# A change to a kernel

A Trainium2 kernel in raw Bass. Each change is traced through the code before it is run; then its result is given, and at the end why.

## The inputs

The reference program's inputs, by name, type and shape:

~~~text
x: float32 [8, 128, 256]
ctx_2048: float32 [8, 128, 256]
mask_BxS2_bk0: bool [8, 128]
L0_xattn_W_qkv: float32 [768, 256]
L0_xattn_W_o: float32 [256, 256]
L0_xattn_beta_q: float32 []
L0_xattn_beta_k: float32 []
L0_xattn_gate: float32 []
L0_xattn_log_tau: float32 []
L0_ffn_gate_w: float32 [256, 8]
L0_ffn_w1: float32 [8, 256, 128]
L0_ffn_b1: float32 [8, 128]
L0_ffn_w2: float32 [8, 128, 256]
L0_ffn_b2: float32 [8, 256]
L0_ffn_shared_w1: float32 [256, 256]
L0_ffn_shared_b1: float32 [256]
L0_ffn_shared_w2: float32 [256, 256]
L0_ffn_shared_b2: float32 [256]
L1_xattn_Wq: float32 [256, 256]
L1_xattn_Wk: float32 [256, 256]
L1_xattn_Wv: float32 [256, 256]
L1_ffn_gate_w: float32 [8, 256]
L1_ffn_w1: float32 [8, 256, 176]
L1_ffn_w3: float32 [8, 256, 176]
L1_ffn_w2: float32 [8, 176, 256]
L1_ffn_sw1: float32 [256, 352]
L1_ffn_sw3: float32 [256, 352]
L1_ffn_sw2: float32 [352, 256]
L2_ffn_router_w: float32 [64, 256]
L2_ffn_gate_up_proj: float32 [64, 128, 256]
L2_ffn_down_proj: float32 [64, 256, 64]
L2_ffn_shared_gate_w: float32 [64, 256]
L2_ffn_shared_up_w: float32 [64, 256]
L2_ffn_shared_down_w: float32 [256, 64]
L2_ffn_shared_expert_gate_w: float32 [1, 256]
L3_xattn_Wh: float32 [2, 128, 128]
L3_xattn_wg_w: float32 [256, 256]
L3_xattn_wo_w: float32 [256, 256]
L3_xattn_gn_gamma: float32 [256]
L3_xattn_gn_beta: float32 [256]
L3_ffn_w_gate: float32 [256, 8]
L3_ffn_w_gate_up: float32 [8, 256, 256]
L3_ffn_w_down: float32 [8, 128, 256]
L3_ffn_w_sh_gate_up: float32 [256, 1024]
L3_ffn_w_sh_down: float32 [512, 256]
~~~

## The kernel

This version passes the check below. Parts that the changes do not touch are left out, as marked.

~~~python
from contextlib import ExitStack
import concourse.bass as bass
from concourse import mybir
F32 = mybir.dt.float32
F32R = mybir.dt.float32r
F16 = mybir.dt.float16
BF16 = mybir.dt.bfloat16
I32 = mybir.dt.int32
U8 = mybir.dt.uint8
ALU = mybir.AluOpType
ACT = mybir.ActivationFunctionType
AX = mybir.AxisListType
P = 128
D = 256
K = D // P
B = 8
T = B * P
PAIRS = B // 2
HALF = T // 2
# ... lines 20 to 24 left out
HD1 = D // HEADS1
# ... lines 26 to 49 left out
_at = len(SMALL) * K * D
for _f in FFN:
    GATE_AT.append(_at)
    _at += K * _f.gate_rows
# ... lines 54 to 62 stand in the diff
    first, second = K * D, 4 * K * D
    return [(ld_s, s_part[:, 0:first], sraw[:, 0:first]),
            (ld_c, c_part[:, 0, :], craw[:, 0, :]), (ld_c, c_part[:, 1, :], craw[:, 1, :]),
            (ld_s, s_part[:, first:second], sraw[:, first:second]),
            (ld_s, s_part[:, second:WHT_AT], sraw[:, second:WHT_AT])]
def program(nc, x_in, ctx_t, ctx_n, mask_in, small_in, coef_in, b2_in, gamma_in, beta_in,
            decay_in, ident_in, w_in, gates, out, blocks=8):
    with ExitStack() as ctx:
        def sb(name, shape, dt=F32):
            return ctx.enter_context(nc.sbuf_tensor(name, shape, dt))
        def sem(name):
            return ctx.enter_context(nc.semaphore(name))
# ... lines 75 to 77 left out
        ch = sb("ch", [P, K, T], F32R)
        cl = sb("cl", [P, K, T], F32R)
        mk_h = sb("mk_h", [P, 2, T], F32R)
        mk_l = sb("mk_l", [P, 2, T], F32R)
        vw = sb("vw", [P, 2, B, P])
# ... lines 83 to 88 left out
        sw_h = sb("sw_h", [P, WHT_AT], F32R)
        sw_l = sb("sw_l", [P, WHT_AT], F32R)
# ... lines 91 to 122 left out
        craw = early.enter_context(nc.sbuf_tensor("craw", [P, K, T], F32))
        sraw = early.enter_context(nc.sbuf_tensor("sraw", [P, SMALL_W], F32))
# ... lines 125 to 165 left out
        sq = sb1("sq", [P, 2, D])
        ss = sb1("ss", [P, 4, HEADS1])
# ... lines 168 to 170 left out
        qf = sb1("qf", [P, 4, D])
# ... lines 172 to 174 left out
        qst = sb1("qst", [P, 4, GROUPS1, P], F16)
        e1 = sb1("e1", [P, 4, HALF])
        eh = sb1("eh", [P, 4, HALF], F16)
        el = sb1("el", [P, 4, HALF], F16)
        o3 = sb1("o3", [P, 2, 16, HD1])
        oy = sb1("oy", [P, 2, 16, HD1])
        r3 = sb1("r3", [P, 2, 16])
        one.close()
        ps = ctx.enter_context(nc.psum_tensor("ps", [P, 8, 512], F32))
        ps16 = ps[:, :, :].bitcast(F16)
        ld_x, ld_c, ld_s, ld_m, ld_n = sem("ld_x"), sem("ld_c"), sem("ld_s"), sem("ld_m"), sem("ld_n")
        w_loaded = [sem("w_loaded0"), sem("w_loaded1")]
        g_loaded = [sem("g_loaded0"), sem("g_loaded1")]
        g_stored, stored = sem("g_stored"), sem("stored")
        const_ready = sem("const_ready")
        dve_step = sem("dve_step")
        ld_i = sem("ld_i")
        split_hi, split_lo, small_lo = sem("split_hi"), sem("split_lo"), sem("small_lo")
        pre_ps, pre_hi, pre_lo = sem("pre_ps"), sem("pre_hi"), sem("pre_lo")
        mv_ready, rstd_ready = sem("mv_ready"), sem("rstd_ready")
        xn_ready, xt_ps, xh_ready, xl_ready = sem("xn_ready"), sem("xt_ps"), sem("xh_ready"), sem("xl_ready")
        coef_exp = sem("coef_exp")
        sc_ps, sc_read, negm_ready, ex_ready = sem("sc_ps"), sem("sc_read"), sem("negm_ready"), sem("ex_ready")
        ep_ready, ept_ps, ept_ready = sem("ep_ready"), sem("ept_ps"), sem("ept_ready")
        y_ps, x_added = sem("y_ps"), sem("x_added")
        up_ps, s_ready, sg_ready, t_ready = sem("up_ps"), sem("s_ready"), sem("sg_ready"), sem("t_ready")
        th_ready, tl_ready, dn_ps = sem("th_ready"), sem("tl_ready"), sem("dn_ps")
        wup_hi, wup_lo, wdn_hi, wdn_lo = sem("wup_hi"), sem("wup_lo"), sem("wdn_hi"), sem("wdn_lo")
        lt_ps, lt_ready, lg_ps = sem("lt_ps"), sem("lt_ready"), sem("lg_ps")
        ld_ready, le_ready, gw_ready = sem("ld_ready"), sem("le_ready"), sem("gw_ready")
        gt_ps, gt_ready = sem("gt_ps"), sem("gt_ready")
        qk_ps, qk_sq, ss_read = sem("qk_ps"), sem("qk_sq"), sem("ss_read")
        qn_ready, st_hi, st_lo = sem("qn_ready"), sem("st_hi"), sem("st_lo")
        qt_ps, qt_ready = sem("qt_ps"), sem("qt_ready")
# ... lines 209 to 215 stand in the diff
        def small(n, k):
            return slice((n * K + k) * D, (n * K + k + 1) * D)
        def key_bank(z):
            return (2, 3)[z % 2] if z < 4 else (1, 3)[z % 2]
        def gate_cols(n, k):
            return slice(GATE_AT[n] + k * FFN[n].gate_rows, GATE_AT[n] + (k + 1) * FFN[n].gate_rows)
        LAYERS = [n for n in range(4) if 2 * n + 1 < blocks]
        CHUNKS = sum(FFN[n].chunks for n in LAYERS)
        def norms_before(block):
            return PAIRS * (block + (1 if block > 6 else 0))
# ... lines 226 to 257 left out
        def _(sp):
# ... lines 259 to 268 left out
            def load(n, c, i):
# ... lines 270 to 272 left out
                if i is None:
                    src = w_in[n][c]
                else:
                    src = w_in[n][bass.ds(2 * i + c, 1), :, :].rearrange("o p c -> (o p) c")
# ... lines 277 to 285 left out
        def _(pool):
            pool.memset(mhalf[:, :], -0.5).then_inc(const_ready, 1)
            pool.wait_ge(const_ready, 1)
            def power(block, p):
                r = PAIRS * block + p
                pool.wait_ge(mv_ready, r + 1)
                pool.tensor_tensor(rstd[:, r % 2, :], var_eps[:, r % 2, :], mhalf[:, 0:2],
                                   ALU.pow).then_inc(rstd_ready, 1)
            def norm(block):
                for p in range(PAIRS):
                    power(block, p)
# ... lines 297 to 301 left out
            def stack_low(z):
                pool.wait_ge(st_hi, z + 1)
                for r in (1, 3):
                    last = pool.tensor_tensor(stk[:, z % 2, :, r, :], qf[:, z % 4, :].rearrange("p (n d) -> p n d", d=HD1),
                                              stk[:, z % 2, :, 0, :], ALU.subtract)
                last.then_inc(st_lo, 1)
            def gate(n, c, i):
# ... lines 309 to 313 left out
                for h in range(2):
                    pool.wait_ge(s_ready, after(i, 2 * g + h + 1, 4))
                    pool.wait_ge(t_ready, after(i, 2 * (g - 1) + h + 1, 4))
                    pool.tensor_tensor(sg[:, h, :], s_act[:, h, :], gb[:, slot, h * HALF:(h + 1) * HALF],
                                       ALU.mult).then_inc(sg_ready, 1)
# ... lines 319 to 322 left out
            for n in (3, 4):
                _, dst, src = SPLITS(ld_c, ld_s, craw, sraw, cl, sw_l)[n]
                hi = SPLITS(ld_c, ld_s, craw, sraw, ch, sw_h)[n][1]
                pool.wait_ge(split_hi, n + 1)
                pool.tensor_tensor(dst, src, hi.bitcast(F32), ALU.subtract).then_inc(small_lo, 1)
            for p in range(PAIRS):
                if p and blocks > 1:
                    power(1, p - 1)
                for b in (2 * p, 2 * p + 1):
                    third(b)
                if p == PAIRS - 1 and blocks > 1:
                    power(1, p)
                if p % 2:
                    for z in range(2 * p - 2, 2 * p + 2):
# ... lines 337 to 350 stand in the diff
            if blocks > 5:
                norm(5)
                every_chunk(pool, 2, gate)
            if blocks > 6:
                norm(6)
                pool.wait_ge(mv3_ready, 1)
                pool.tensor_tensor(rs3[:, :], ve3[:, :], mhalf[:, :], ALU.pow).then_inc(rs3_ready, 1)
                for b in range(B):
# ... lines 359 to 361 left out
                    pool.tensor_tensor(yb[:, b % 2, :], ya[:, b % 2, :], gam[:, :], ALU.mult).then_inc(yb_ready, 1)
# ... lines 363 to 366 left out
        def _(pe):
            def product(dst, lhs, rhs, start=True, stop=True):
                last = None
                for k in range(K):
                    (ah, al), (bh, bl) = lhs(k), rhs(k)
                    for m, (a, b_) in enumerate(((ah, bh), (ah, bl), (al, bh))):
                        last = pe.matmul(dst, a, b_, start=start and k == 0 and m == 0,
                                         stop=stop and k == K - 1 and m == 2, skip_group_check=True)
                return last
            def x_tile(b):
                return lambda k: (xs[:, k, b, 0, :], xs[:, k, b, 1, :])
# ... lines 378 to 383 left out
            def weight(n, at_=0, size=D):
                def of(k):
                    a = (n * K + k) * D + at_
                    return sw_h[:, a:a + size], sw_l[:, a:a + size]
                return of
            def turn(q, bank):
                pe.wait_ge(xn_ready, q + 1)
                for k in range(K):
                    for t in range(2):
                        at_ = k * D + t * P
                        last = pe.transpose(ps[:, bank, at_:at_ + P], xn[:, (2 * q + t) % 4, k * P:(k + 1) * P], ident[:, :])
                last.then_inc(xt_ps, 1)
            def norm(block):
                for p in range(PAIRS):
                    turn(norms_before(block) + p, 4 + p)
            def keys0():
                for j in range(2):
                    for h in range(2):
                        pe.wait_ge(split_lo, 3)
                        product(ps[:, 2 * j + h, :], weight(0, j * P, P), ctx_cols(h * HALF, HALF)).then_inc(pre_ps, 1)
            def values0():
                pe.wait_ge(small_lo, 1)
                for p in range(PAIRS):
                    for t in range(2):
                        last = product(ps[:, 4 + p, t * D:(t + 1) * D], ctx_tile(2 * p + t), weight(1))
                    last.then_inc(pre_ps, 1)
                pe.wait_ge(pre_hi, 5)
                for h in range(2):
# ... lines 412 to 421 stand in the diff
                    part = stk[:, z % 2, 4 * g:4 * g + 4, :, :].rearrange("p j r d -> p (j r d)")
                    last = pe.transpose(ps16[:, bank, g * P:(g + 1) * P], part, ident16[:, :])
                last.then_inc(qt_ps, 1)
            def keys_values(b):
                if b % 4 >= 2:
                    pe.wait_ge(qk_sq, b - 1)
                    pe.wait_ge(r1_ready, b - 1)
                elif b >= 4:
                    pe.wait_ge(qt_ready, b - 1)
                product(ps[:, 2 + b % 2, 0:D], ctx_tile(b), weight(2)).then_inc(qk_ps, 1)
                product(ps[:, 2 + b % 2, D:2 * D], ctx_tile(b), weight(3)).then_inc(v_ps, 1)
            def key_stacks(z):
                if z % 4 < 2:
                    pe.wait_ge(qk_sq, z + 3)
                    pe.wait_ge(r1_ready, z + 3)
# ... lines 437 to 443 stand in the diff
                        for m, (a, b_) in enumerate(parts):
# ... lines 445 to 462 stand in the diff
                pe.wait_ge(pre_lo, 4)
                def scores(p):
                    for b in (2 * p, 2 * p + 1):
                        pe.wait_ge(xl_ready, p + 1)
                        if b >= 2:
                            pe.wait_ge(sc_read, b - 1)
                        product(ps[:, b % 2, 0:D], x_tile(b),
                                lambda k: (mk_h[:, k, p * D:(p + 1) * D], mk_l[:, k, p * D:(p + 1) * D])).then_inc(sc_ps, 1)
                scores(0)
                pe.wait_ge(xl_ready, PAIRS)
# ... lines 473 to 477 left out
                for p in range(PAIRS):
# ... lines 479 to 483 left out
                    pe.wait_ge(pre_hi, 8)
# ... lines 485 to 503 left out
            def attend2():
                nb = norms_before(4)
# ... lines 506 to 539 left out
            def down(n, c, i):
# ... lines 541 to 544 left out
                for b in range(B):
                    if b % 4 == 0:
                        pe.wait_ge(tl_ready, after(i, 2 * g + b // 4 + 1, 4))
                    dst = ps[:, 4 + b // 2, (b % 2) * D:(b % 2 + 1) * D]
                    t = slice(b * P, (b + 1) * P)
                    parts = ((th, wdn_h), (th, wdn_l), (tl, wdn_h))
                    for m, (a, w) in enumerate(parts):
                        last = pe.matmul(dst, a[:, g % 2, t], w[:, g % 2, :],
                                         start=c == 0 and i is None and b % 2 == 0 and m == 0,
                                         stop=c == f.chunks - 1 and m == 2, skip_group_check=True)
                    if c == f.chunks - 1 and b in (1, 3, 5):
                        last.then_inc(y_ps, 1)
# ... lines 557 to 566 stand in the diff
                    pe.wait_ge(lt_ready, 2 * n + h + 1)
                    for t in range(4):
                        last = pe.transpose(ps[:, 5 + 2 * h, t * LP:t * LP + f.gate_rows],
                                            lgt[0:f.gate_rows, h, t * P:(t + 1) * P],
# ... lines 571 to 602 left out
            def scores1(u):
                b, s, j = u // 8, (u // 4) % 2, u % 4
                if j == 0:
                    pe.wait_ge(qt_ready, B + b + 1)
                if u >= 4:
                    pe.wait_ge(e1_ready, u - 3)
                r = slice(32 * j, 32 * j + 32)
                for g in range(4):
                    last = pe.matmul(ps[:, j, g * P:(g + 1) * P], kst[r, b, 4 * s + g, :], qst[r, b % 4, 4 * s + g, :],
                                     start=True, stop=True)
                last.then_inc(s1_ps, 1)
            def mix1(u):
                b, s, j = u // 8, (u // 4) % 2, u % 4
                pe.wait_ge(el_ready, u + 1)
                if j == 0 and b:
                    pe.wait_ge(o1_read, 2 * b + s - 1)
                for g in range(4):
                    head = 4 * (4 * s + g) + j
                    at_ = (head - 16 * s) * VW
                    for m, e in enumerate((eh, el)):
                        last = pe.matmul(ps[:, 4 + s, at_:at_ + VW], e[:, j, g * P:(g + 1) * P], vp[:, b, head, :],
# ... lines 624 to 652 stand in the diff
                for b in range(B):
                    pe.wait_ge(xl_ready, nb + b // 2 + 1)
                    for h in range(2):
                        for m, w in enumerate((mk_h, mk_l)):
# ... lines 657 to 661 left out
                for b in range(B):
                    if b >= 2:
                        pe.wait_ge(wr_ready, b - 1)
                    product(ps[:, 2 + b % 2, 0:D], x_tile(b), weight(5)).then_inc(wg_ps, 1)
# ... lines 666 to 671 left out
                for p in range(PAIRS):
                    q = nb + PAIRS + p
                    if p >= 2:
                        pe.wait_ge(xl_ready, q - 1)
# ... lines 676 to 698 left out
        def _(act):
            def high(q, p, bank):
                act.wait_ge(xt_ps, q + 1)
                act.activation(xs[:, :, 2 * p:2 * p + 2, 0, :],
                               ps[:, bank, :].rearrange("p (k t c) -> p k t c", k=K, t=2), ACT.Copy).then_inc(xh_ready, 1)
            def norm(block):
                for p in range(PAIRS):
                    high(norms_before(block) + p, p, 4 + p)
# ... lines 707 to 718 left out
            def gate_rows_load(n, c, i):
# ... lines 720 to 726 left out
                for r, size, e in segments(n, c):
                    if i is None:
                        src = gates[n][e:e + 1, :]
                    else:
                        src = gates[n][bass.ds((4 if n == 2 else 2) * i + e, 1), :]
# ... lines 732 to 742 left out
            def chunk(n, c, i):
# ... lines 744 to 753 left out
                    split_down(*nxt, i)
                for h in range(2):
                    act.wait_ge(t_ready, after(i, 2 * g + h + 1, 4))
# ... lines 757 to 764 stand in the diff
                if n == 0:
                    stack_high(4)
                    stack_high(5)
                split_up(n, 1, None)
                for h in range(2):
                    act.wait_ge(ld_ready, 2 * n + h + 1)
                    if f.gate_rows > f.experts:
                        act.activation(le[:, h, :, f.experts:f.gate_rows], lg[:, h, :, f.experts:f.gate_rows], ACT.Exp, scale=-1.0)
                    act.activation(le[:, h, :, 0:f.experts], le[:, h, :, 0:f.experts], ACT.Exp).then_inc(le_ready, 1)
# ... lines 774 to 779 left out
                for h in range(2):
                    act.wait_ge(gt_ps, 2 * n + h + 1)
                    act.activation(gt[0:f.gate_rows, h * HALF:(h + 1) * HALF], ps[0:f.gate_rows, 4 + 2 * h, :],
                                   ACT.Copy).then_inc(gt_ready, 1)
# ... lines 784 to 825 left out
            def attend2():
                norm(4)
                for i in range(B + 1):
# ... lines 829 to 834 left out
                    if i >= 1:
# ... lines 836 to 838 left out
                        act.activation(ept[:, z % 2, :], ps[:, 2 + z % 2, 0:P], ACT.Copy).then_inc(ept_ready, 1)
            def raw(z, src):
                act.wait_ge(qk_ps, z + 1)
                if z >= 4:
                    act.wait_ge(st_lo, z - 3)
                act.activation(qf[:, z % 4, :], src, ACT.Copy)
                if z >= 2:
                    act.wait_ge(ss_read, z - 1)
                act.activation(sq[:, z % 2, :], src, ACT.Square).then_inc(qk_sq, 1)
            def stack_high(z):
                act.wait_ge(qn_ready, z + 1)
                if z >= 2:
                    act.wait_ge(qt_ps, z - 1)
                for r in ((0, 2) if z < B else (0, 1)):
                    last = act.activation(stk[:, z % 2, :, r, :], qf[:, z % 4, :].rearrange("p (n d) -> p n d", d=HD1), ACT.Copy)
                last.then_inc(st_hi, 1)
            def stack_out(z, src, dst):
                act.wait_ge(qt_ps, z + 1)
                if z >= B + 4:
# ... lines 858 to 888 stand in the diff
                for b in range(B):
                    act.wait_ge(wg_ps, b + 1)
                    act.activation(wr[:, b, :], ps[:, 2 + b % 2, 0:D], ACT.Relu).then_inc(wr_ready, 1)
                for p in range(PAIRS):
                    high(nb + PAIRS + p, p, p % 2)
            def split_high(n):
                wait, dst, src = SPLITS(ld_c, ld_s, craw, sraw, ch, sw_h)[n]
                act.wait_ge(wait, 16)
                act.activation(dst, src, ACT.Copy).then_inc(split_hi, 1)
# ... lines 898 to 902 left out
            act.activation(cwork[:, 1:2], cvec[:, 3:4], ACT.Exp).then_inc(coef_exp, 1)
            split_high(3)
            for m in range(4):
                act.wait_ge(pre_ps, m + 1)
                act.activation(mk_h[:, m // 2, (m % 2) * HALF:(m % 2 + 1) * HALF], ps[:, m, :], ACT.Copy).then_inc(pre_hi, 1)
            exponentials0(0)
            split_high(4)
            for p in range(PAIRS):
                act.wait_ge(pre_ps, 5 + p)
# ... lines 912 to 935 left out
        def _(dve):
            steps = [0]
            def step(instruction):
                instruction.then_inc(dve_step, 1)
                steps[0] += 1
                return steps[0]
            def stats(block, p):
                r = PAIRS * block + p
                if block:
                    dve.wait_ge(x_added, r - PAIRS + 1)
                for t in range(2):
                    n = step(dve.bn_stats(stat[:, r % 2, t, :], x[:, 2 * p + t, :]))
                dve.wait_ge(dve_step, n)
                for t in range(2):
                    n = step(dve.bn_aggr(mv[:, r % 2, t, :], stat[:, r % 2, t, :]))
                dve.wait_ge(dve_step, n)
                dve.tensor_scalar(var_eps[:, r % 2, :], mv[:, r % 2, :, 1], LN_EPS, None, ALU.add).then_inc(mv_ready, 1)
            def normal(block, p):
                r, q = PAIRS * block + p, norms_before(block) + p
                dve.wait_ge(rstd_ready, r + 1)
                if q >= 2:
                    dve.wait_ge(xt_ps, q - 1)
                for t in range(2):
                    last = dve.tensor_scalar(xn[:, (2 * q + t) % 4, :], x[:, 2 * p + t, :], mv[:, r % 2, t, 0:1],
                                             rstd[:, r % 2, t:t + 1], ALU.subtract, ALU.mult)
                last.then_inc(xn_ready, 1)
            def low(q, p, bank):
                dve.wait_ge(xh_ready, q + 1)
                dve.tensor_tensor(xs[:, :, 2 * p:2 * p + 2, 1, :],
                                  ps[:, bank, :].rearrange("p (k t c) -> p k t c", k=K, t=2),
                                  xs[:, :, 2 * p:2 * p + 2, 0, :].bitcast(F32), ALU.subtract).then_inc(xl_ready, 1)
            def add_bank(block, p):
# ... lines 968 to 970 left out
                else:
                    dve.wait_ge(y_ps, {1: 0, 3: 3, 5: 6, 6: 9, 7: 13}[block] + p + 1)
                xp = x[:, 2 * p:2 * p + 2, :].rearrange("p t d -> p (t d)")
                dve.tensor_tensor(xp, ps[:, 4 + p, :], xp, ALU.add).then_inc(x_added, 1)
            def add_scaled(block, p):
                o = 0 if block == 0 else B
                dve.wait_ge(av_ps, o + 2 * p + 2)
                for t in range(2):
                    b = 2 * p + t
# ... lines 980 to 996 stand in the diff
                        low(nb + i - 2, i - 2, 4 + i - 2)
            def rsqrt(v, y, a, b_, minus_half):
                n = step(dve.tensor_scalar(a.bitcast(I32), v.bitcast(I32), 1, None, ALU.logical_shift_right))
                step(dve.tensor_scalar(minus_half, v, -0.5, None, ALU.mult))
                dve.wait_ge(dve_step, n)
                n = step(dve.tensor_scalar(y.bitcast(I32), a.bitcast(I32), -1.0, float(0x5F3759DF), ALU.mult, ALU.add))
                for _ in range(3):
                    dve.wait_ge(dve_step, n)
                    n = step(dve.tensor_tensor(a, y, y, ALU.mult))
                    dve.wait_ge(dve_step, n)
                    n = step(dve.tensor_tensor(b_, a, minus_half, ALU.mult))
                    dve.wait_ge(dve_step, n)
                    n = step(dve.scalar_tensor_tensor(y, b_, 1.5, y, ALU.add, ALU.mult))
                dve.wait_ge(dve_step, n)
            def front0(p):
                pair, n = (0, 1), [0, 0]
                s, w, m = sc, work, top
                for t in pair:
# ... lines 1015 to 1018 left out
                    dve.tensor_scalar(s[:, t, :], ps[:, t, t * P:(t + 1) * P], cwork[:, 7:8], None, ALU.mult).then_inc(sc_read, 1)
# ... lines 1020 to 1043 left out
                for t in pair:
                    b = 2 * p + t
                    dve.wait_ge(dve_step, n[t])
                    dve.reciprocal(rsum[:, b:b + 1], esum[:, b:b + 1]).then_inc(ep_ready, 1)
            def attend0():
                nb = norms_before(1)
                heads = lambda a: a.rearrange("p (n d) -> p n d", d=HD1)
                for p in range(PAIRS):
                    front0(p)
                    if p == 0:
                        dve.wait_ge(pre_hi, 9)
                        dve.tensor_tensor(g_l[:, :, :], ps[:, 4, 0:2 * P].rearrange("p (h d) -> p h d", h=2),
                                          g_h[:, :, :].bitcast(F32), ALU.subtract).then_inc(pre_lo, 1)
# ... lines 1057 to 1059 left out
                    if p:
                        add_scaled(0, p - 1)
                        if blocks > 1:
                            stats(1, p - 1)
                    for b in (2 * p, 2 * p + 1):
                        squares(b)
                        dve.wait_ge(v1_ready, b + 1)
                        if b >= 2:
                            dve.wait_ge(v3_ready, b - 1)
# ... lines 1069 to 1075 stand in the diff
                        normal(1, p - 1)
                    if p >= 2 and blocks > 1:
                        low(nb + p - 2, p - 2, 4 + p - 2)
                add_scaled(0, PAIRS - 1)
                if blocks > 1:
                    stats(1, PAIRS - 1)
# ... lines 1082 to 1088 stand in the diff
                z = B + b
                dve.wait_ge(sc_ps, z + 1)
                dve.wait_ge(ex_ready, z - 1)
                s, w = sc[:, z % 2, :], work[:, z % 2, :]
                dve.scalar_tensor_tensor(w, ps[:, z % 2, (b % 2) * P:(b % 2 + 1) * P], D ** -0.5,
                                         maskf[:, b, :], ALU.mult, ALU.mult).then_inc(sc_read, 1)
                dve.wait_ge(sc_read, z + 1)
                n = step(dve.tensor_tensor(s, w, maskb[:, b, :], ALU.add))
                dve.wait_ge(dve_step, n)
                dve.tensor_reduce(negm[:, z % 2:z % 2 + 1], s, AX.X, ALU.max, negate=True).then_inc(negm_ready, 1)
            def scale2(p):
# ... lines 1100 to 1102 left out
                dve.wait_ge(dve_step, n)
                n = step(dve.tensor_tensor(rsum[:, two], rsum[:, two], valid[:, two], ALU.mult))
                dve.wait_ge(dve_step, n)
            def low_up(n, c, i):
# ... lines 1107 to 1109 left out
                dve.tensor_tensor(wup_l[:, g % 2, 0:u], wraw[:, g % 2, 0:u], wup_h[:, g % 2, 0:u].bitcast(F32),
                                  ALU.subtract).then_inc(wup_lo, 1)
# ... lines 1112 to 1116 left out
            def chunk(n, c, i):
# ... lines 1118 to 1142 left out
                for h in range(2):
                    dve.wait_ge(th_ready, after(i, 2 * g + h + 1, 4))
                    half = slice(h * HALF, (h + 1) * HALF)
                    dve.tensor_tensor(tl[:, g % 2, half], tt[:, h, :], th[:, g % 2, half].bitcast(F32),
                                      ALU.subtract).then_inc(tl_ready, 1)
            def route_max(n):
                f = FFN[n]
                e, rows_, k = f.experts, f.gate_rows, [0, 0]
                for h in range(2):
                    dve.wait_ge(lg_ps, 2 * n + h + 1)
                    src = ps[:, 5 + 2 * h, 0:4 * LP].rearrange("p (t e) -> p t e", e=LP)[:, :, 0:rows_]
# ... lines 1154 to 1162 left out
            def route_weights(n):
# ... lines 1164 to 1167 left out
                for h in both:
                    dve.wait_ge(dve_step, start)
# ... lines 1170 to 1173 left out
                for h in both:
                    dve.wait_ge(dve_step, k[h])
                    k[h] = step(dve.tensor_reduce(S[:, h, 0:4], M[:, h, :, 0:e], AX.X, ALU.add))
                for h in both:
                    dve.wait_ge(dve_step, k[h])
                    k[h] = step(dve.reciprocal(S[:, h, 4:8], S[:, h, 0:4]))
                    if rows_ > e:
                        k[h] = step(dve.reciprocal(M[:, h, :, e], S[:, h, 8:12]))
                for h in both:
                    dve.wait_ge(dve_step, k[h])
                    dve.tensor_tensor(M[:, h, :, 0:e], M[:, h, :, 0:e], S[:, h, 4:8].unsqueeze(2).broadcast_to([P, 4, e]),
                                      ALU.mult).then_inc(gw_ready, 1)
            def experts(n):
                if n == 0:
                    k = step(dve.memset(gt[0:FFN[0].experts + 1, :], 1.0))
                route_max(n)
# ... lines 1190 to 1202 stand in the diff
                rsqrt(flat(ss), flat(nw_y), flat(nw_a), flat(nw_b), flat(nw_h))
            def scaled(z):
# ... lines 1205 to 1254 stand in the diff
                for h in range(2):
                    n = step(dve.tensor_copy(a1[:, h, :], ps[:, h, 0:P]))
                    dve.wait_ge(dve_step, n)
                    n = step(dve.tensor_tensor(a1[:, h, :], ps[:, h, P:2 * P], a1[:, h, :], ALU.add))
                    dve.wait_ge(dve_step, n)
                    n = step(dve.tensor_tensor(a1[:, h, :], a1[:, h, :], dec[:, h, :], ALU.mult))
                    dve.wait_ge(dve_step, n)
                    n = step(dve.scalar_tensor_tensor(at[:, h, :], a1[:, h, :], -1.0, a1[:, h, :], ALU.mult, ALU.max))
                    dve.wait_ge(dve_step, n)
# ... lines 1264 to 1268 left out
                dve.wait_ge(dve_step, n)
                for b in range(B):
                    n = step(dve.bn_aggr(mv3[:, b, :], st3[:, b, :, :].rearrange("p h s -> p (h s)")))
                dve.wait_ge(dve_step, n)
                dve.tensor_scalar(ve3[:, :], mv3[:, :, 1], GN_EPS, None, ALU.add).then_inc(mv3_ready, 1)
# ... lines 1274 to 1322 left out
            for m in range(4):
                dve.wait_ge(pre_hi, m + 1)
                half = slice((m % 2) * HALF, (m % 2 + 1) * HALF)
# ... lines 1326 to 1366 left out
        out.append(np.concatenate(cols, axis=1))
# ... lines 1368 to 1375 left out
def kernel(**inputs):
# ... lines 1377 to 1419 left out
    gates = [nc.dram_tensor(f"gates{n}", (FFN[n].gate_rows, T), F32, kind="Internal").ap() for n in range(4)]
# ... lines 1421 to 1424 left out
~~~

## The check

Each version is built for the chip and then run in the instruction-level simulator with its race detector on. The run must end, and the outputs must be finite and agree with the reference within bounds. A version can fail by a data race, a semaphore race, a deadlock, NaN or inf, wrong values, a read of memory that it has not written, or a refusal by the build. The simulator fills memory that was never written with NaN and refuses most reads of bytes that still belong to an earlier tile. The race detector takes semaphore waits and drains, with what follows from them, as order. Queue order serves between TensorE's matmuls and transposes, except in the row-tile case below; on another engine it does not order a compute instruction's write after an earlier compute instruction's read, whatever the distance. It also counts as data races, when nothing orders them, two engines on one PSUM bank and 32-partition quadrant, reads included; two matmuls from different row tiles of one tiling mode into one bank and quadrant; and two Pool instructions in which different Q7 cores both read or both write the same 16 partitions, the cores being counted from each operand's start partition. A wait on an engine's compute instruction covers its earlier compute instructions. Most reads of SBUF or PSUM bytes last written under another tensor's name are refused, padding included.

## Change 1, to the kernel above

~~~diff
--- before.py
+++ after.py
@@ -54,9 +54,21 @@
 WH_AT = _at
 LP = 66
 LD_M = 16 * 6
-SCHEDULE1 = [("tile", 0), ("raw", 4), ("raw", 5), ("tile", 1), ("raw", 6), ("raw", 7), ("scale", 7),
-             ("tile", 2), ("stack", 4), ("stack", 5), ("tile", 3), ("stack", 6), ("stack", 7),
-             ("tile", 4), ("tile", 5), ("tile", 6), ("tile", 7)]
+SCHEDULE1 = {
+    0: [("low", 1), ("turn", 1), ("high", 2)], 1: [("out", 1), ("low", 2)], 2: [("turn", 2), ("high", 3)],
+    3: [("out", 2), ("low", 3)], 4: [("turn", 3)], 5: [("out", 3)],
+    6: [("raw", 2)], 8: [("raw", 3)], 10: [("scale", 1)], 11: [("rows", 4), ("rows", 5), ("rows", 6), ("rows", 7)],
+    12: [("high", 4)], 13: [("low", 4), ("high", 5)], 14: [("turn", 4)], 15: [("low", 5)],
+    16: [("out", 4), ("turn", 5)], 17: [("high", 6)], 18: [("out", 5), ("low", 6)], 19: [("turn", 6), ("high", 7)],
+    20: [("low", 7)], 21: [("out", 6), ("turn", 7)], 28: [("out", 7)],
+}
+for _p in range(PAIRS - 1):
+    for _u, _what in ((20, "stats"), (21, "power"), (22, "normal"), (23, "xturn"), (24, "xhigh"), (25, "xlow")):
+        SCHEDULE1.setdefault(_u + 16 * _p, []).append((_what, _p))
+def between(u, mine):
+    for what, k in SCHEDULE1.get(u, ()):
+        if what in mine:
+            mine[what](k)
 WHT_AT = WH_AT + D
 SMALL_W = WHT_AT + D
 def SPLITS(ld_c, ld_s, craw, sraw, c_part, s_part):
@@ -209,7 +221,7 @@
         v_ps, v1_ready, v2_ready, v3_ready, r1_ready = (
             sem("v_ps"), sem("v1_ready"), sem("v2_ready"), sem("v3_ready"), sem("r1_ready"))
         s1_ps, e1_ready, eh_ready, el_ready = sem("s1_ps"), sem("e1_ready"), sem("eh_ready"), sem("el_ready")
-        o1_ps, o1_read = sem("o1_ps"), sem("o1_read")
+        o1_ps, o1_read, oy_ready = sem("o1_ps"), sem("o1_read"), sem("oy_ready")
         a_ps, a_ready, o_ps, wg_ps, wr_ready = sem("a_ps"), sem("a_ready"), sem("o_ps"), sem("wg_ps"), sem("wr_ready")
         mv3_ready, rs3_ready, ya_ready, yb_ready = sem("mv3_ready"), sem("rs3_ready"), sem("ya_ready"), sem("yb_ready")
         yc_ready, mask_ready, av_ps = sem("yc_ready"), sem("mask_ready"), sem("av_ps")
@@ -337,14 +349,29 @@
                         stack_low(z)
             if blocks > 2:
                 norm(2)
+                def mixed(w):
+                    b, s = w // 2, w % 2
+                    pool.wait_ge(o1_read, w + 1)
+                    pool.tensor_tensor(oy[:, s, :, :], o3[:, s, :, :], r3[:, s, :].unsqueeze(2).broadcast_to([P, 16, HD1]),
+                                       ALU.mult).then_inc(oy_ready, 1)
+                    pool.wait_ge(oy_ready, w + 1)
+                    dst = x[:, b, s * P:(s + 1) * P]
+                    last = pool.tensor_tensor(dst, dst, oy[:, s, :, :].rearrange("p n d -> p (n d)"), ALU.add)
+                    if w % 4 == 3:
+                        last.then_inc(x_added, 1)
                 for u in range(8 * B):
                     pool.wait_ge(e1_ready, u + 1)
                     if u >= 4:
                         pool.wait_ge(o1_ps, u - 3)
                     pool.tensor_scalar(eh[:, u % 4, :], e1[:, u % 4, :], 1.0, 0.0,
                                        ALU.mult, ALU.add).then_inc(eh_ready, 1)
+                    if u % 4 == 2 and u > 4:
+                        mixed(u // 4 - 1)
+                    if blocks > 3:
+                        between(u, {"power": lambda p: power(3, p)})
+                mixed(2 * B - 1)
             if blocks > 3:
-                norm(3)
+                power(3, PAIRS - 1)
                 every_chunk(pool, 1, gate)
             if blocks > 4:
                 norm(4)
@@ -412,10 +439,13 @@
                     wt = sraw[:, WHT_AT + h * P:WHT_AT + (h + 1) * P]
                     last = pe.matmul(ps[:, 4, h * P:(h + 1) * P], wt, wt, start=True, stop=True)
                 last.then_inc(pre_ps, 1)
-            def rows(z, src, n):
-                if z > B:
-                    pe.wait_ge(qk_sq, z)
-                product(ps[:, 6, 0:D], src, weight(n)).then_inc(qk_ps, 1)
+            def queries(r):
+                pe.wait_ge(xl_ready, norms_before(2) + (r + 1 if r < 2 else PAIRS))
+                if r == 3:
+                    pe.wait_ge(qk_sq, B + r)
+                for t in range(2):
+                    last = product(ps[:, 4 + min(r, 2), t * D:(t + 1) * D], x_tile(2 * r + t), weight(4))
+                last.then_inc(qk_ps, 1)
             def stacks(z, bank):
                 pe.wait_ge(st_lo, z + 1)
                 for g in range(GROUPS1):
@@ -437,7 +467,7 @@
                 else:
                     pe.wait_ge(qt_ready, z - 1)
                 stacks(z, key_bank(z))
-            def prepare_last():
+            def last_keys():
                 for h in range(2):
                     for s in range(2):
                         parts = ((g_h, ch), (g_h, cl), (g_l, ch))
@@ -445,18 +475,18 @@
                             last = pe.matmul(ps[:, 2 * h + s, :], a[:, h, :], b_[:, h, s * HALF:(s + 1) * HALF],
                                              start=m == 0, stop=m == 2)
                         last.then_inc(pre_ps, 1)
-                for b in range(B):
-                    if b < 4:
-                        pe.wait_ge(pre_lo, 6 + b)
-                    else:
-                        pe.wait_ge(pre_hi, 14 + b - 4)
-                    for h in range(2):
-                        t = slice(b * P, (b + 1) * P)
-                        wh = slice(WH_AT, WH_AT + D)
-                        for m, (a, w) in enumerate(((ch, sw_h), (ch, sw_l), (cl, sw_h))):
-                            last = pe.matmul(ps[:, b % 4, h * D:(h + 1) * D], a[:, h, t], w[:, wh],
-                                             start=m == 0, stop=m == 2)
-                    last.then_inc(pre_ps, 1)
+            def last_values(b):
+                if b < 4:
+                    pe.wait_ge(pre_lo, 6 + b)
+                else:
+                    pe.wait_ge(pre_hi, 14 + b - 4)
+                for h in range(2):
+                    t = slice(b * P, (b + 1) * P)
+                    wh = slice(WH_AT + (h - 1) * P, WH_AT + (h + 1) * P)
+                    for m, (a, w) in enumerate(((ch, sw_h), (ch, sw_l), (cl, sw_h))):
+                        last = pe.matmul(ps[:, b % 4, h * D:(h + 1) * D], a[:, h, t], w[:, wh],
+                                         start=m == 0, stop=m == 2)
+                last.then_inc(pre_ps, 1)
             def attend0():
                 norm(0)
                 keys0()
@@ -557,10 +587,14 @@
                 last.then_inc(dn_ps, 1)
             def experts(n):
                 f, nb = FFN[n], norms_before(2 * n + 1)
-                if n:
+                if n >= 2:
                     norm(2 * n + 1)
+                elif n == 1:
+                    turn(nb + PAIRS - 1, 7)
                 def logits(h):
                     pe.wait_ge(xl_ready, nb + 2 * h + 2)
+                    if n == 1:
+                        pe.wait_ge(o1_read, 2 * B)
                     gate_w = lambda k: (sw_h[:, gate_cols(n, k)], sw_l[:, gate_cols(n, k)])
                     product(ps[0:f.gate_rows, 4 + 2 * h, :], gate_w, x_half(h)).then_inc(lt_ps, 1)
                 def logit_rows(h):
@@ -624,29 +658,37 @@
                                          start=j == 0 and g == 0 and m == 0, stop=True, skip_group_check=True)
                 last.then_inc(o1_ps, 1)
             def attend1():
-                norm(2)
-                prepare_last()
-                pe.wait_ge(xl_ready, norms_before(2) + PAIRS)
-                def raw(b):
-                    rows(B + b, x_tile(b), 4)
-                def stack(b):
+                nb = norms_before(2)
+                last_keys()
+                turn(nb, 4)
+                turn(nb + 1, 5)
+                last_values(0)
+                last_values(1)
+                queries(0)
+                turn(nb + 2, 6)
+                last_values(2)
+                last_values(3)
+                queries(1)
+                turn(nb + 3, 7)
+                for b in range(4, B):
+                    last_values(b)
+                def turn_stack(b):
                     if b:
                         pe.wait_ge(qt_ready, B + b)
                     stacks(B + b, 7)
-                def tile(b):
-                    for u in range(8 * b, 8 * b + 8):
-                        if u + 4 < 8 * B:
-                            scores1(u + 4)
-                        mix1(u)
-                for b in range(4):
-                    raw(b)
-                for b in range(4):
-                    stack(b)
+                pe.wait_ge(xl_ready, nb + PAIRS)
+                turn_stack(0)
                 pe.wait_ge(pre_hi, 21)
                 for u in range(4):
                     scores1(u)
-                for what, b in SCHEDULE1:
-                    {"raw": raw, "tile": tile, "scale": lambda b: None, "stack": stack}[what](b)
+                mine = {"raw": queries, "turn": turn_stack}
+                if blocks > 3:
+                    mine["xturn"] = lambda p: turn(norms_before(3) + p, 6)
+                for u in range(8 * B):
+                    if u + 4 < 8 * B:
+                        scores1(u + 4)
+                    mix1(u)
+                    between(u, mine)
             def retain():
                 nb = norms_before(6)
                 norm(6)
@@ -757,8 +799,10 @@
                     act.activation(th[:, g % 2, h * HALF:(h + 1) * HALF], tt[:, h, :], ACT.Copy).then_inc(th_ready, 1)
             def experts(n):
                 f = FFN[n]
-                if n:
+                if n >= 2:
                     norm(2 * n + 1)
+                elif n == 1:
+                    high(norms_before(3) + PAIRS - 1, PAIRS - 1, 7)
                 for h in range(2):
                     act.wait_ge(lt_ps, 2 * n + h + 1)
                     act.activation(lgt[0:f.gate_rows, h, :], ps[0:f.gate_rows, 4 + 2 * h, :], ACT.Copy).then_inc(lt_ready, 1)
@@ -858,31 +902,46 @@
                     act.wait_ge(s1_ps, 8 * (z - B - 4) + 8)
                 act.activation(dst.rearrange("p g t -> p (g t)"), src, ACT.Copy).then_inc(qt_ready, 1)
             def attend1():
-                norm(2)
+                nb = norms_before(2)
                 for m in range(4):
                     act.wait_ge(pre_ps, 10 + m)
                     act.activation(mk_h[:, m // 2, (m % 2) * HALF:(m % 2 + 1) * HALF], ps[:, m, :], ACT.Copy).then_inc(pre_hi, 1)
-                for b in range(B):
+                def last_values(b):
                     act.wait_ge(pre_ps, 14 + b)
-                    for h in range(2):
-                        last = act.activation(vw[:, h, b, :], ps[:, b % 4, h * D + h * P:h * D + (h + 1) * P], ACT.Copy)
-                    last.then_inc(pre_hi, 1)
-                def tile(b):
-                    for u in range(8 * b, 8 * b + 8):
-                        act.wait_ge(s1_ps, u + 1)
-                        if u >= 4:
-                            act.wait_ge(el_ready, u - 3)
-                        act.activation(e1[:, u % 4, :], ps[:, u % 4, :], ACT.Exp, scale=HD1 ** -0.5).then_inc(e1_ready, 1)
-                def stack(b):
-                    stack_high(B + b)
-                    stack_out(B + b, ps16[:, 7, :], qst[:, b % 4, :, :])
-                for b in range(4):
-                    raw(B + b, ps[:, 6, 0:D])
-                for b in range(4):
-                    stack(b)
-                for what, b in SCHEDULE1:
-                    {"raw": lambda b: raw(B + b, ps[:, 6, 0:D]), "tile": tile, "scale": lambda b: None,
-                     "stack": stack}[what](b)
+                    act.activation(vw[:, :, b, :], ps[:, b % 4, :].rearrange("p (h e) -> p h e", h=2)[:, :, P:2 * P],
+                                   ACT.Copy).then_inc(pre_hi, 1)
+                def queries(r):
+                    act.wait_ge(qk_ps, B + r + 1)
+                    act.wait_ge(st_lo, B if r < 2 else B + 2 * r - 2)
+                    src = ps[:, 4 + min(r, 2), :].rearrange("p (t d) -> p t d", t=2)
+                    act.activation(qf[:, 2 * (r % 2):2 * (r % 2) + 2, :], src, ACT.Copy)
+                    act.wait_ge(ss_read, B + r)
+                    act.activation(sq[:, :, :], src, ACT.Square).then_inc(qk_sq, 1)
+                high(nb, 0, 4)
+                high(nb + 1, 1, 5)
+                last_values(0)
+                last_values(1)
+                queries(0)
+                high(nb + 2, 2, 6)
+                last_values(2)
+                last_values(3)
+                queries(1)
+                high(nb + 3, 3, 7)
+                for b in range(4, B):
+                    last_values(b)
+                out = lambda b: stack_out(B + b, ps16[:, 7, :], qst[:, b % 4, :, :])
+                stack_high(B)
+                stack_high(B + 1)
+                out(0)
+                mine = {"raw": queries, "high": lambda b: stack_high(B + b), "out": out}
+                if blocks > 3:
+                    mine["xhigh"] = lambda p: high(norms_before(3) + p, p, 6)
+                for u in range(8 * B):
+                    act.wait_ge(s1_ps, u + 1)
+                    if u >= 4:
+                        act.wait_ge(el_ready, u - 3)
+                    act.activation(e1[:, u % 4, :], ps[:, u % 4, :], ACT.Exp, scale=HD1 ** -0.5).then_inc(e1_ready, 1)
+                    between(u, mine)
             def retain():
                 nb = norms_before(6)
                 norm(6)
@@ -980,17 +1039,18 @@
                     last = dve.scalar_tensor_tensor(x[:, b, :], ps[:, 4 + p, t * D:(t + 1) * D], rsum[:, b:b + 1],
                                                     x[:, b, :], ALU.mult, ALU.add)
                 last.then_inc(x_added, 1)
-            def boundary(block, add, done=0):
+            def boundary(block, add, also=None):
                 nb = norms_before(block + 1)
                 if block + 1 >= blocks:
-                    for p in range(done, PAIRS):
+                    for p in range(PAIRS):
                         add(block, p)
                     return
                 for i in range(PAIRS + 2):
                     if i < PAIRS:
-                        if i >= done:
-                            add(block, i)
+                        add(block, i)
                         stats(block + 1, i)
+                        if also:
+                            also(i)
                     if 1 <= i <= PAIRS:
                         normal(block + 1, i - 1)
                     if i >= 2:
@@ -1069,7 +1129,7 @@
                         dve.tensor_tensor(heads(vres[:, b % 2, 0, :]), heads(ps[:, 2 + b % 2, D:2 * D]), vp[:, b, :, 0:HD1],
                                           ALU.subtract).then_inc(r1_ready, 1)
                     if p == 1:
-                        scales(3)
+                        scales(4)
                         for z in range(4):
                             scaled(z)
                     if p and blocks > 1:
@@ -1082,7 +1142,7 @@
                     low(nb + PAIRS - 2, PAIRS - 2, 4 + PAIRS - 2)
                     normal(1, PAIRS - 1)
                     low(nb + PAIRS - 1, PAIRS - 1, 4 + PAIRS - 1)
-                    scales(7)
+                    scales(B)
                     for z in range(4, 8):
                         scaled(z)
             def front2(b):
@@ -1190,13 +1250,13 @@
                 low_up(n, 1, None)
                 route_weights(n)
                 every_chunk(dve, n, chunk)
-                boundary(2 * n + 1, add_bank)
+                boundary(2 * n + 1, add_bank, last_keys if n == 0 else None)
             def squares(z):
                 dve.wait_ge(qk_sq, z + 1)
                 dve.tensor_reduce(ss[:, z % 4, :], sq[:, z % 2, :].rearrange("p (n d) -> p n d", d=HD1),
                                   AX.X, ALU.add).then_inc(ss_read, 1)
-            def scales(z):
-                dve.wait_ge(ss_read, z + 1)
+            def scales(count):
+                dve.wait_ge(ss_read, count)
                 flat = lambda a: a[:, :, :].rearrange("p t n -> p (t n)")
                 n = step(dve.tensor_scalar(flat(ss), flat(ss), 1.0 / HD1, RMS_EPS, ALU.mult, ALU.add))
                 dve.wait_ge(dve_step, n)
@@ -1205,50 +1265,53 @@
                 heads = lambda a: a.rearrange("p (n d) -> p n d", d=HD1)
                 dve.tensor_tensor(heads(qf[:, z % 4, :]), heads(qf[:, z % 4, :]),
                                   nw_y[:, z % 4, :].unsqueeze(2).broadcast_to([P, HEADS1, HD1]), ALU.mult).then_inc(qn_ready, 1)
-            def stack(z):
-                scaled(z)
+            def squares2(r):
+                dve.wait_ge(qk_sq, B + r + 1)
+                dve.tensor_reduce(ss[:, 2 * (r % 2):2 * (r % 2) + 2, :], sq[:, :, :].rearrange("p t (n d) -> p t n d", d=HD1),
+                                  AX.X, ALU.add).then_inc(ss_read, 1)
+            def stack_low(z):
                 dve.wait_ge(st_hi, z + 1)
                 for r in (2, 3):
                     last = dve.tensor_tensor(stk[:, z % 2, :, r, :], qf[:, z % 4, :].rearrange("p (n d) -> p n d", d=HD1),
                                              stk[:, z % 2, :, 0, :], ALU.subtract)
                 last.then_inc(st_lo, 1)
             def mixed(w):
-                b, s = w // 2, w % 2
+                s = w % 2
                 dve.wait_ge(o1_ps, 4 * w + 4)
+                if w >= 2:
+                    dve.wait_ge(oy_ready, w - 1)
                 src = ps[:, 4 + s, 0:16 * VW].rearrange("p (n c) -> p n c", c=VW)
                 parts = src[:, :, 0:3 * HD1].rearrange("p n (r d) -> p n d r", d=HD1)
-                step(dve.tensor_reduce(o3[:, s, :, :], parts, AX.X, ALU.add))
+                dve.tensor_reduce(o3[:, s, :, :], parts, AX.X, ALU.add)
                 dve.reciprocal(r3[:, s, :], src[:, :, 3 * HD1]).then_inc(o1_read, 1)
-                dve.wait_ge(o1_read, w + 1)
-                n = step(dve.tensor_tensor(oy[:, s, :, :], o3[:, s, :, :], r3[:, s, :].unsqueeze(2).broadcast_to([P, 16, HD1]), ALU.mult))
-                dve.wait_ge(dve_step, n)
-                dst = x[:, b, s * P:(s + 1) * P]
-                last = dve.tensor_tensor(dst, dst, oy[:, s, :, :].rearrange("p n d -> p (n d)"), ALU.add)
-                if w % 4 == 3:
-                    last.then_inc(x_added, 1)
+            def last_keys(m):
+                dve.wait_ge(pre_hi, 10 + m)
+                half = slice((m % 2) * HALF, (m % 2 + 1) * HALF)
+                dve.tensor_tensor(mk_l[:, m // 2, half], ps[:, m, :], mk_h[:, m // 2, half].bitcast(F32),
+                                  ALU.subtract).then_inc(pre_lo, 1)
             def attend1():
-                nb = norms_before(2)
-                for m in range(4):
-                    dve.wait_ge(pre_hi, 10 + m)
-                    half = slice((m % 2) * HALF, (m % 2 + 1) * HALF)
-                    dve.tensor_tensor(mk_l[:, m // 2, half], ps[:, m, :], mk_h[:, m // 2, half].bitcast(F32),
-                                      ALU.subtract).then_inc(pre_lo, 1)
-                def tile(b):
-                    for u in range(8 * b, 8 * b + 8):
-                        dve.wait_ge(eh_ready, u + 1)
-                        dve.tensor_tensor(el[:, u % 4, :], e1[:, u % 4, :], eh[:, u % 4, :], ALU.subtract).then_inc(el_ready, 1)
-                        if u % 4 == 1 and u > 4:
-                            mixed(u // 4 - 1)
+                nb = norms_before(3)
+                squares2(0)
+                squares2(1)
+                scales(B + 2)
                 for b in range(4):
-                    squares(B + b)
-                scales(B + 3)
-                for b in range(4):
-                    stack(B + b)
-                for what, b in SCHEDULE1:
-                    {"raw": lambda b: squares(B + b), "tile": tile, "scale": lambda b: scales(B + b),
-                     "stack": lambda b: stack(B + b)}[what](b)
+                    scaled(B + b)
+                stack_low(B)
+                mine = {"raw": squares2, "scale": lambda g: scales(B + 4), "rows": lambda b: scaled(B + b),
+                        "low": lambda b: stack_low(B + b)}
+                if blocks > 3:
+                    mine.update(stats=lambda p: stats(3, p), normal=lambda p: normal(3, p), xlow=lambda p: low(nb + p, p, 6))
+                for u in range(8 * B):
+                    dve.wait_ge(eh_ready, u + 1)
+                    dve.tensor_tensor(el[:, u % 4, :], e1[:, u % 4, :], eh[:, u % 4, :], ALU.subtract).then_inc(el_ready, 1)
+                    if u % 4 == 1 and u > 4:
+                        mixed(u // 4 - 1)
+                    between(u, mine)
                 mixed(2 * B - 1)
-                boundary(2, None, done=PAIRS)
+                if blocks > 3:
+                    stats(3, PAIRS - 1)
+                    normal(3, PAIRS - 1)
+                    low(nb + PAIRS - 1, PAIRS - 1, 7)
             def retain():
                 nb = norms_before(6)
                 dve.wait_ge(a_ps, 1)
~~~

### Trace

1. The hunks in order.
- SCHEDULE1 becomes a dict by trip `u`; `between` dispatches.
- New semaphore `oy_ready`.
- Pool gets `mixed`, which multiplies `o3` by `r3` into `oy`, adds into `x` and increments `x_added`; `power(3, p)` moves inside the loop.
- PE: `rows` becomes `queries(r)`, two tiles per bank (4, 5, 6, 6). `prepare_last` splits into `last_keys` and `last_values(b)`, with `wh` moved 128 columns to the left for h=0. `experts(1)` runs only the turn for pair 3, in bank 7, with a wait on `o1_read`. `attend1` is reordered.
- ACT: `experts(1)` runs one `high`; `attend1` interleaves `high`, `last_values` and `queries`.
- DVE: `boundary` takes `also` in place of `done`; `scales` takes a count; `squares2` and `stack_low` are new; `mixed` shrinks; `last_keys` runs inside `boundary(1, ...)`; `attend1` is rebuilt.

2. Does the moved `wh` pick the right columns or leave the tile? For h=0 the slice is WH_AT-128 to WH_AT+128, and for h=1 it is WH_AT to WH_AT+256 = WHT_AT, the width of `sw_h`. ACT now reads columns P:2P of each half: WH_AT..+128 for h=0, WH_AT+128..+256 for h=1. The old read took h*D+h*P of the full slice, which are the same weights. The extra left columns lie in the gate section, covered by `s_part[:, second:WHT_AT]`. Values agree.

3. Can `last_keys` on PE start before banks 0-3 are free? It no longer follows `norm(2)`. The `down` matmuls of the last chunk wait `tl_ready` for both halves. That DVE step follows `th_ready` and `tt`, so reads of the up products in that chain precede it; the exact up-bank reads are left out. `g_l` is incremented on `pre_lo` (5th) much earlier on DVE, so the same wait covers it. Nothing open shows here.

4. Are the `pre_lo` and `pre_hi` counts right? `pre_lo`: 4 for `mk_l`, 1 for `g_l`, then `last_keys(m)` makes 6..9; `last_values(b)` for b<4 waits 6+b. `pre_hi`: 9 up to `g_h`, keys 10..13, values 14..21; `last_values(4)` waits 14, after ACT read bank 0. They match.

5. Does Pool's `mixed` race on `oy` and `o3`? DVE waits `oy_ready` w-1 before rewriting `o3[:, s]`, which is the multiply of w-2. Pool rewrites `oy[:, s]` at w; the add of w-2 precedes the multiply of w-1, whose completion was waited with `oy_ready` w, and a wait on an engine's compute instruction covers its earlier compute instructions. `x_added` rises at w = 3, 7, 11, 15, giving 9..12; `stats(3, p)` waits 12+p-4+1 = 9+p. In order.

6. Does bank 6 stay clean? `queries(2)` waits `xl_ready` nb+4, `queries(3)` waits `qk_sq` B+3. The first `xturn` (u=23) waits `xn_ready` from DVE `normal` at u=22, after `squares2(3)` at u=8 waited for the square. The later ones follow `xlow` on DVE. Bank 7 in `experts(1)` follows `normal(3, 3)`, after the e1/eh/el chain past ACT's out at u=28. Ordered.

7. Next, progress from `boundary(1, add_bank, last_keys)` into `attend1`, traced across engines with nb = norms_before(2).
- DVE, i=0: `add`, `stats`, `last_keys(0)` waits `pre_hi` 10. PE `last_keys` follows the last `down`, ACT copies, so 10 arrives. i=1..3 likewise.
- i=1: `normal(2, 0)`; i=2: `normal(2, 1)`, `low(nb, 0, 4)`; i=3: `normal(2, 2)`, `low(nb+1, 1, 5)`; i=4: `normal(2, 3)`, `low(nb+2, 2, 6)`; i=5: `low(nb+3, 3, 7)`.
- PE: turn 4, turn 5, values 0 and 1, `queries(0)` on `xl_ready` nb+1, turn 6, values 2 and 3, `queries(1)` on `xl_ready` nb+2, turn 7 on `xn_ready` nb+4. Each is reachable.
- ACT: `high` 0, `high` 1, values 0 and 1, `queries(0)`, `high` 2, values 2 and 3, `queries(1)`, and only then `high(nb + 3, 3, 7)`.

8. Does ACT get through `queries(0)`? It waits `qk_ps` 9, `st_lo` 8, then `ss_read` B+0 = 8. In `attend0`, `squares(b)` runs for b = 0..7, one increment each, so `ss_read` is 8. It passes, and `high` 2 supplies `xh_ready` nb+3 for DVE's i=4.

9. Does ACT get through `queries(1)`? The copy needs `qk_ps` 10 and `st_lo` 8: both met. Then `act.wait_ge(ss_read, B + r)` asks 9. The ninth increment can come only from `squares2(0)`, whose name is new in this diff. Its first call is the first statement of DVE `attend1`: `squares2(0)`. The other call is through `mine["raw"]`, later still. The increments agree with `scales(B + 2)` waiting for 10 after two calls, so no hidden extra increment fits.

10. Can DVE reach `squares2(0)` first? DVE `experts(0)` ends with `boundary(1, add_bank, last_keys)`, whose i=5 trip calls `low(nb + 3, 3, 7)`, beginning `dve.wait_ge(xh_ready, q + 1)` with q = nb+3, so nb+4. That increment is the `activation` in ACT's `high(nb + 3, 3, 7)`, which stands after `queries(1)` in ACT's stream. No other instruction supplies it: the old `norm(2)` on ACT is removed. ACT waits for `ss_read` 9 behind DVE's `low`, and DVE waits for `xh_ready` nb+4 behind ACT's square. The Trainium skill states that ScalarE and VectorE queues are strict FIFO, so neither stream passes its blocked wait. Every schedule closes this cycle.

11. Do the others escape it? PE writes turn 7 and values 4 and 5, whose `pre_hi` 14 and 15 were met. Values 6 and 7 need 16 and 17, which ACT gave with values 2 and 3. PE then stops at `xl_ready` nb+PAIRS. Pool stops at `e1_ready` 1. Nothing increments either semaphore from outside.

12. Weighing: the tile-loop schedule, the Pool accumulation and the bank reuse show no fault in the printed lines. The cycle between ACT's `queries(1)` and DVE's `low` for pair 3 is certain, and comes before the loop is entered. The forecast is a deadlock.

Verdict before the run: it deadlocks (chance of passing: 3 in 100).

### Result

The version deadlocked.

~~~text
DeadlockException: Deadlock detected!
simulate(): machine quiescent with 27 timeline(s) still parked — deadlock:
  core 0 I-104: parked on SemWait { wait: SyncWait { sync_type: semaphore, id: 139, ant_name: Some("t_ready"), wait_mode: sem_ge_imm, wait_value: Some(22), wait_reg: None }, receive_overhead_ns: 0 }
  core 0 I-1703: parked on SemWait { wait: SyncWait { sync_type: semaphore, id: 125, ant_name: Some("xl_ready"), wait_mode: sem_ge_imm, wait_value: Some(12), wait_reg: None }, receive_overhead_ns: 12 }
  core 0 I-315: parked on SemWait { wait: SyncWait { sync_type: semaphore, id: 169, ant_name: Some("e1_ready"), wait_mode: sem_ge_imm, wait_value: Some(1), wait_reg: None }, receive_overhead_ns: 35 }
  core 0 I-5111: parked on SemWait { wait: SyncWait { sync_type: semaphore, id: 157, ant_name: Some("ss_read"), wait_mode: sem_ge_imm, wait_value: Some(9), wait_reg: None }, receive_overhead_ns: 8 }
[cut]
~~~

## Trying a fix

Steps 9 and 10 found it: I-5111, at `ss_read` 9, is ACT in `queries(1)`, ahead of `high(nb + 3, 3, 7)`. PE's `xl_ready` 12 and Pool's `e1_ready` 1 follow from it. The printed message is cut before any DVE line.

~~~diff
--- before.py
+++ after.py
@@ -926,6 +926,6 @@
                 last_values(2)
                 last_values(3)
+                high(nb + 3, 3, 7)
                 queries(1)
-                high(nb + 3, 3, 7)
                 for b in range(4, B):
                     last_values(b)
~~~

ACT's `high(nb + 3, 3, 7)` now needs only PE's turn into bank 7, and PE's `queries(1)` before that turn waits for `xl_ready` nb+2, not for ACT's square. DVE then finishes pair 3 and reaches `squares2(0)`, which gives `ss_read` 9. No count or bank changes. The tile loop has not yet run; recounting its waits closes no cycle, but a race hidden there or in left-out lines remains the main risk. Chance of passing: 85 in 100.

The patched version passed the check.

The pass confirms the cycle and its cure: DVE's pair-3 `low` gets its `xh_ready` before ACT asks for the ninth `ss_read`. It says nothing of a chip, on which the patched version was not run. ACT's copy and square of `queries(1)` now stand behind pair 3's turn and `high`. That no DVE line is shown is likely: the owner of `t_ready` 22 is not printed.

## Why change 1 failed

The rule comes from the code: streams that run in order must not wait on each other in a cycle. The Trainium skill ("Debugging Trainium Hangs") lists an unsatisfiable set of semaphore waits as a cause of hangs, so the unpatched version would hang a chip too; that was not run. In the earlier kernel ACT's `norm(2)` issued all four `high` copies before any `raw` of `attend1`, so no wait of the query work could hold one back.

The trace in hindsight. The forecast was right, and by the real cause. Steps 9 and 10 decided it, and steps 7 and 8 correctly traced ACT and DVE up to the block. Step 11's stops appear in the message.

Step 9 has a false sentence: "The other call is through `mine["raw"]`, later still." A direct `squares2(1)` also follows `squares2(0)`; the step's own "two calls" needs it, and the finding stands. Nor is `squares2(0)` literally the first statement of DVE's `attend1`: `nb = norms_before(3)`, which issues no instruction, stands before it.

Step 3 rested partly on left-out lines about the up banks. The patched version keeps the accesses of steps 2 to 6, so the simulator's check, though not a chip, met no fault there. The parked `t_ready` 22 was not forecast; its owner is not printed.

To carry over. When a change interleaves stages of in-order engines that earlier ran as whole phases, list for each wait the instruction that supplies its value, and check that this supplier does not stand, directly or through further engines, behind a wait for something that the waiting engine issues only after its own wait.
